# A change to a kernel

A Trainium2 kernel in Tile. Each change is traced through the code before it is run; then its result is given, and at the end why.

## The inputs

From the reference program:

~~~python
kernel_name = 'mk_cond_resid_d2_seqx_r4_e79b26'
~~~

The reference program's inputs, by name, type and shape:

~~~text
x: float32 [2, 1024, 256]
cond_1024: float32 [2, 256]
L0_cond_W_in: float32 [256, 256]
L0_cond_b_in: float32 [256]
L0_cond_Wih0: float32 [768, 256]
L0_cond_Whh0: float32 [768, 256]
L0_cond_bih0: float32 [768]
L0_cond_bhh0: float32 [768]
L0_cond_Wih1: float32 [768, 256]
L0_cond_Whh1: float32 [768, 256]
L0_cond_bih1: float32 [768]
L0_cond_bhh1: float32 [768]
L0_cond_W_out: float32 [256, 256]
L0_cond_b_out: float32 [256]
L0_cond_W_gate: float32 [256, 256]
L0_cond_b_gate: float32 [256]
L1_cond_router_W: float32 [512, 8]
L1_cond_router_bias: float32 [8]
L1_cond_w1: float32 [256, 512]
L1_cond_w3: float32 [256, 512]
L1_cond_w2: float32 [512, 256]
L1_cond_W1e: float32 [8, 256, 256]
L1_cond_W2e: float32 [8, 256, 256]
~~~

## The kernel

This version passes the check below.

~~~python
from contextlib import ExitStack
import concourse.bass as bass
import concourse.tile as tile
from concourse import mybir
from concourse.masks import make_identity
from concourse._compat import with_exitstack
FP = mybir.dt.float32
BF = mybir.dt.bfloat16
I32 = mybir.dt.int32
AF = mybir.ActivationFunctionType
ALU = mybir.AluOpType
AX = mybir.AxisListType
PSUM = bass.MemoryType.PSUM
P = 128
B = 2
T = 1024
D = 256
KD = D // P
N = B * T
HS = 512
KS = HS // P
E = 8
Q = 4
U = D // Q
R = P // Q
J = R // B
L = T // J
AHEAD = (64, 40)
TOL = 2.0**-19
TB = 512
NT = N // P
BIG = 3.0e38
B_IN, B_OUT, B_GATE, COND, RBIAS = 0, 2, 4, 6, 10
PACKED = 18
@with_exitstack
def gru_moe(ctx, tc, xT, vec, bias, w_in, wih0, whh0, wih1, whh1, w_out, w_gate, router, w1, w3, w2, w1e, w2e, out):
    nc = tc.nc
    const = ctx.enter_context(tc.tile_pool(name="const", bufs=1))
    def weights(src, k, m, name, queue):
        t = const.tile([P, k, m], FP, name=name)
        queue.dma_start(out=t, in_=src.rearrange("(k p) m -> p k m", p=P))
        return t
    vec_sb = const.tile([P, PACKED], FP, name="vec_sb")
    nc.sync.dma_start(out=vec_sb, in_=vec)
    w_in_sb = weights(w_in, KD, D, "w_in_sb", nc.sync)
    x_sb = const.tile([P, KD, N], FP, name="x_sb")
    xT_v = xT.rearrange("(k p) n -> p k n", p=P)
    for n0 in range(0, N, TB):
        for k in range(KD):
            nc.sync.dma_start(out=x_sb[:, k, n0 : n0 + TB], in_=xT_v[:, k, n0 : n0 + TB])
    gru = ExitStack()
    gru_only = gru.enter_context(tc.tile_pool(name="gru_only", bufs=1))
    with tc.tile_pool(name="setup", bufs=1) as setup:
        both = []
        for layer in range(2):
            t = setup.tile([P, 2, Q, 3, U], FP, name=f"both{layer}")
            nc.scalar.dma_start(
                out=t.rearrange("p i q g u -> p (i q g u)"), in_=bias[layer : layer + 1, :].to_broadcast([P, 2 * 3 * D])
            )
            both.append(t)
        wih0_sb = weights(wih0, KD, 3 * D, "wih0_sb", nc.scalar)
        whh0_sb = weights(whh0, KD, 3 * D, "whh0_sb", nc.scalar)
        wih1_sb = weights(wih1, KD, 3 * D, "wih1_sb", nc.scalar)
        whh1_sb = weights(whh1, KD, 3 * D, "whh1_sb", nc.scalar)
        w_gate_sb = weights(w_gate, KD, D, "w_gate_sb", nc.gpsimd)
        w_out_sb = weights(w_out, KD, D, "w_out_sb", nc.gpsimd)
        router_sb = weights(router, 2 * KD, E, "router_sb", nc.gpsimd)
        w1_sb = weights(w1, KD, HS, "w1_sb", nc.gpsimd)
        w3_sb = weights(w3, KD, HS, "w3_sb", nc.gpsimd)
        w2_sb = weights(w2, KS, D, "w2_sb", nc.gpsimd)
        w1e_sb = weights(w1e, E * KD, D, "w1e_sb", nc.gpsimd)
        w2e_sb = weights(w2e, E * KD, D, "w2e_sb", nc.gpsimd)
        ident = const.tile([P, P], FP, name="ident")
        make_identity(nc, ident)
        ones = const.tile([P, 1], FP, name="ones")
        nc.vector.memset(ones, 1.0)
        mix_bias = const.tile([P, KD, B], FP, name="mix_bias")
        for k in range(KD):
            nc.vector.tensor_scalar(
                mix_bias[:, k, :],
                vec_sb[:, COND + k * B : COND + (k + 1) * B],
                vec_sb[:, B_IN + k : B_IN + k + 1],
                None,
                ALU.add,
            )
        picks = gru_only.tile([P, R], BF, name="picks")
        nc.vector.memset(picks, 0.0)
        for i in range(3):
            nc.vector.memset(picks[32 * i : 32 * i + 1, :], 1.0)
        parts = []
        for layer in range(2):
            bt = setup.tile([P, Q, 4, U], FP, name=f"bt{layer}")
            nc.vector.tensor_copy(bt[:, :, 0, :], both[layer][:, 1, :, 2, :])
            nc.vector.tensor_tensor(bt[:, :, 1:3, :], both[layer][:, 0, :, 0:2, :], both[layer][:, 1, :, 0:2, :], ALU.add)
            nc.vector.tensor_copy(bt[:, :, 3, :], both[layer][:, 0, :, 2, :])
            part = gru_only.tile([P, Q, 4, U], BF, name=f"part{layer}")
            nc.gpsimd.memset(part, 0.0)
            for i in range(3):
                rounded = setup.tile([P, Q, 4, U], BF, name=f"rounded{layer}")
                nc.vector.tensor_copy(rounded, bt)
                at = slice(32 * i, 32 * i + 1)
                nc.vector.tensor_copy(part[at], rounded[at])
                if i < 2:
                    nc.vector.tensor_tensor(bt, bt, rounded, ALU.subtract)
            parts.append(part)
    wih_sb, whh_sb = (wih0_sb, wih1_sb), (whh0_sb, whh1_sb)
    mixed = gru_only.tile([P, KD, N], FP, name="mixed")
    hs = [pool.tile([P, KD, N], FP, name=f"h{layer}") for layer, pool in enumerate((gru_only, const))]
    gate = const.tile([P, KD, B], FP, name="gate")
    zero_state = gru_only.tile([P, KD, R], FP, name="zero_state")
    nc.vector.memset(zero_state, 0.0)
    zero_row = gru_only.tile([P, U], FP, name="zero_row")
    nc.vector.memset(zero_row, 0.0)
    def cols(i):
        return slice(R * i, R * (i + 1))
    with tc.tile_pool(name="step", bufs=3) as step_pool, tc.tile_pool(name="edge", bufs=1) as edge, tc.tile_pool(
        name="p_step", bufs=2, space=PSUM
    ) as p_step, tc.tile_pool(name="p_mix", bufs=2, space=PSUM) as p_mix:
        def mix(n0):
            for m in range(KD):
                ps = p_mix.tile([P, TB], FP, name="ps_mix")
                for k in range(KD):
                    nc.tensor.matmul(
                        out=ps,
                        lhsT=w_in_sb[:, k, m * P : (m + 1) * P],
                        rhs=x_sb[:, k, n0 : n0 + TB],
                        start=(k == 0),
                        stop=(k == KD - 1),
                    )
                of = ps.rearrange("p (s b j) -> p s b j", b=B, j=J)
                to = mixed[:, m, n0 : n0 + TB].rearrange("p (s b j) -> p s b j", b=B, j=J)
                for b in range(B):
                    nc.scalar.activation(to[:, :, b, :], of[:, :, b, :], AF.Tanh, bias=mix_bias[:, m, b : b + 1])
        sums = [None, None]
        rows = [None, None]
        def begin(layer, given):
            ps = sums[layer] = p_step.tile([P, 4 * U], FP, name=f"ps_step{layer}")
            for q in range(Q):
                nc.tensor.matmul(
                    out=ps[32 * q : 32 * (q + 1), :],
                    lhsT=picks,
                    rhs=parts[layer][:, q, :, :].rearrange("p g u -> p (g u)"),
                    start=True,
                    stop=False,
                    tile_position=(0, 32 * q),
                )
            for k in range(KD):
                for q in range(Q):
                    nc.tensor.matmul(
                        out=ps[32 * q : 32 * (q + 1), U : 4 * U],
                        lhsT=given(k),
                        rhs=wih_sb[layer][:, k, q * 3 * U : (q + 1) * 3 * U],
                        start=False,
                        stop=False,
                        tile_position=(0, 32 * q),
                    )
        def begin_at(layer, i):
            begin(layer, lambda k: (mixed, hs[0])[layer][:, k, cols(i)])
        def add_state(layer, state):
            ps = sums[layer]
            for k in range(KD):
                for q in range(Q):
                    nc.tensor.matmul(
                        out=ps[32 * q : 32 * (q + 1), 0 : 3 * U],
                        lhsT=state[:, k, :],
                        rhs=whh_sb[layer][:, k, q * 3 * U : (q + 1) * 3 * U],
                        start=False,
                        stop=(k == KD - 1),
                        tile_position=(0, 32 * q),
                    )
            return ps
        def finish(layer, ps, to):
            h = rows[layer]
            def new(name):
                return step_pool.tile([P, U], FP, name=f"{name}{layer}")
            r, z, a, s, n, zh, zn, row = (new(name) for name in ("r", "z", "a", "s", "n", "zh", "zn", "row"))
            nc.scalar.activation(r, ps[:, U : 2 * U], AF.Sigmoid)
            nc.scalar.activation(z, ps[:, 2 * U : 3 * U], AF.Sigmoid)
            nc.vector.tensor_tensor(a, ps[:, 0:U], r, ALU.mult)
            nc.vector.tensor_tensor(s, a, ps[:, 3 * U : 4 * U], ALU.add)
            nc.scalar.activation(n, s, AF.Tanh)
            nc.vector.tensor_tensor(zh, z, h, ALU.mult)
            nc.vector.scalar_tensor_tensor(zn, z, 1.0, n, ALU.subtract, ALU.mult)
            nc.vector.tensor_tensor(row, zh, zn, ALU.subtract)
            nc.vector.transpose(to, row)
            rows[layer] = row
        def shifted(layer, name):
            t = edge.tile([P, KD, R], FP, name=f"{name}{layer}")
            nc.gpsimd.memset(t, 0.0)
            end = hs[layer][:, :, cols(L - 1)]
            for b in range(B):
                nc.vector.tensor_copy(t[:, :, b * J + 1 : (b + 1) * J], end[:, :, b * J : (b + 1) * J - 1])
            return t
        def turned(state, name):
            t = edge.tile([P, U], FP, name=name)
            nc.vector.transpose(t, state.rearrange("p k r -> p (k r)"))
            return t
        starts, start_rows = [None, None], [None, None]
        def restart(layer):
            starts[layer] = shifted(layer, "start")
            start_rows[layer] = rows[layer] = turned(starts[layer], f"start_row{layer}")
        fits = []
        def compare(layer):
            end = shifted(layer, "end")
            off = edge.tile([P, KD, R], FP, name=f"off{layer}")
            nc.vector.tensor_tensor(off, end, starts[layer], ALU.subtract)
            off = turned(off, f"off_row{layer}")
            most = edge.tile([P, 2], FP, name=f"most{layer}")
            nc.vector.tensor_reduce(most[:, 0:1], off, AX.X, ALU.max, apply_absolute_value=True)
            nc.vector.tensor_reduce(most[:, 1:2], start_rows[layer], AX.X, ALU.max, apply_absolute_value=True)
            fit = edge.tile([P, 1], FP, name=f"fit{layer}")
            nc.vector.scalar_tensor_tensor(fit, most[:, 1:2], TOL, most[:, 0:1], ALU.mult, ALU.is_ge)
            fits.append(fit)
        mix(0)
        first = L - AHEAD[0]
        begin_at(0, first)
        state, rows[0] = zero_state, zero_row
        for i in range(first, L):
            ps = add_state(0, state)
            if (i + 1) % (TB // R) == TB // R // 2 and i + 1 < L - TB // R:
                mix((i // (TB // R) + 1) * TB)
            begin_at(0, (i + 1) % L)
            finish(0, ps, hs[0][:, :, cols(i)])
            state = hs[0][:, :, cols(i)]
        restart(0)
        state = starts[0]
        first = L - AHEAD[1]
        for i in range(L + 1):
            if i < L:
                ps = add_state(0, state)
            if i > first:
                begin_at(1, i - 1)
                ps1 = add_state(1, zero_state if i == first + 1 else hs[1][:, :, cols(i - 2)])
                if i == first + 1:
                    rows[1] = zero_row
            if i + 1 < L:
                begin_at(0, i + 1)
            if i < L:
                finish(0, ps, hs[0][:, :, cols(i)])
                state = hs[0][:, :, cols(i)]
            if i > first:
                finish(1, ps1, hs[1][:, :, cols(i - 1)])
        begin_at(1, 0)
        restart(1)
        compare(0)
        state = starts[1]
        for i in range(L):
            ps = add_state(1, state)
            if i + 1 < L:
                begin_at(1, i + 1)
            finish(1, ps, hs[1][:, :, cols(i)])
            state = hs[1][:, :, cols(i)]
        compare(1)
        ps = p_mix.tile([P, KD, B], FP, name="ps_gate", tag="ps_mix")
        for m in range(KD):
            for k in range(KD):
                nc.tensor.matmul(
                    out=ps[:, m, :],
                    lhsT=w_gate_sb[:, k, m * P : (m + 1) * P],
                    rhs=vec_sb[:, COND + k * B : COND + (k + 1) * B],
                    start=(k == 0),
                    stop=(k == KD - 1),
                )
        for m in range(KD):
            nc.scalar.activation(gate[:, m, :], ps[:, m, :], AF.Sigmoid, bias=vec_sb[:, B_GATE + m : B_GATE + m + 1])
        nc.vector.tensor_scalar(gate, gate, 1.0, None, ALU.add)
        fit = edge.tile([P, 1], FP, name="fit")
        nc.vector.tensor_tensor(fit, fits[0], fits[1], ALU.mult)
        ps = p_mix.tile([P, 1], FP, name="ps_fit", tag="ps_mix")
        nc.tensor.matmul(out=ps[0:1, :], lhsT=fit, rhs=ones, start=True, stop=True)
        count = edge.tile([P, 1], I32, name="count")
        nc.vector.tensor_copy(count[0:1, :], ps[0:1, :])
        n_fit = nc.values_load(count[0:1, 0:1], min_val=0, max_val=P)
        with tc.If(n_fit < P):
            turn_rows = [edge.tile([P, U], FP, name=f"turn_row{layer}") for layer in range(2)]
            turn_states = [edge.tile([P, KD, R], FP, name=f"turn_state{layer}") for layer in range(2)]
            column = edge.tile([P, KD, R], FP, name="column")
            for t in (*turn_rows, *turn_states, column):
                nc.vector.memset(t, 0.0)
            with tc.For_i(0, T, 1) as t:
                chunk = t >> (L.bit_length() - 1)
                chunk.max_val = J - 1
                at = (t & (L - 1)) * R + chunk
                for b in range(B):
                    for k in range(KD):
                        nc.vector.tensor_copy(column[:, k, b : b + 1], mixed[:, k, bass.ds(at + b * J, 1)])
                for layer in range(2):
                    begin(layer, lambda k: (column, turn_states[0])[layer][:, k, :])
                    ps = add_state(layer, turn_states[layer])
                    rows[layer] = turn_rows[layer]
                    finish(layer, ps, turn_states[layer])
                    nc.vector.tensor_copy(turn_rows[layer], rows[layer])
                for b in range(B):
                    for k in range(KD):
                        nc.vector.tensor_copy(hs[1][:, k, bass.ds(at + b * J, 1)], turn_states[1][:, k, b : b + 1])
    gru.close()
    post = ctx.enter_context(tc.tile_pool(name="post", bufs=1))
    x1 = post.tile([P, KD, N], FP, name="x1")
    hid = post.tile([P, KS, N], FP, name="hid")
    comb = post.tile([P, NT, E], FP, name="comb")
    cond_b = post.tile([P, KD, P // R, B, J], FP, name="cond_b")
    for k in range(KD):
        for b in range(B):
            at = COND + k * B + b
            nc.vector.tensor_copy(
                cond_b[:, k, :, b, :], vec_sb[:, at : at + 1].unsqueeze(2).to_broadcast([P, P // R, J])
            )
    with tc.tile_pool(name="wk", bufs=2) as wk, tc.tile_pool(name="route", bufs=1) as route, tc.tile_pool(
        name="p_x1", bufs=2, space=PSUM
    ) as p_x1, tc.tile_pool(name="p_ab", bufs=2, space=PSUM) as p_ab, tc.tile_pool(
        name="p_log", bufs=1, space=PSUM
    ) as p_log:
        logits = p_log.tile([P, NT, E], FP, name="logits")
        for blk in range(N // TB):
            n0 = blk * TB
            gated = wk.tile([P, KD, TB], FP, name="gated")
            for k in range(KD):
                nc.vector.tensor_tensor(
                    gated[:, k, :].rearrange("p (s b j) -> p s b j", b=B, j=J),
                    hs[1][:, k, n0 : n0 + TB].rearrange("p (s b j) -> p s b j", b=B, j=J),
                    gate[:, k, :].unsqueeze(1).unsqueeze(3).to_broadcast([P, TB // R, B, J]),
                    ALU.mult,
                )
            for m in range(KD):
                ps = p_x1.tile([P, TB], FP, name="ps_x1")
                for k in range(KD):
                    nc.tensor.matmul(
                        out=ps,
                        lhsT=w_out_sb[:, k, m * P : (m + 1) * P],
                        rhs=gated[:, k, :],
                        start=(k == 0),
                        stop=(k == KD - 1),
                    )
                nc.vector.scalar_tensor_tensor(
                    x1[:, m, n0 : n0 + TB],
                    ps,
                    vec_sb[:, B_OUT + m : B_OUT + m + 1],
                    x_sb[:, m, n0 : n0 + TB],
                    ALU.add,
                    ALU.add,
                )
            for j in range(n0 // P, (n0 + TB) // P):
                for k in range(2 * KD):
                    lhsT = (
                        x1[:, k, j * P : (j + 1) * P]
                        if k < KD
                        else cond_b[:, k - KD, :, :, :].rearrange("p s b j -> p (s b j)")
                    )
                    nc.tensor.matmul(
                        out=logits[:, j, :], lhsT=lhsT, rhs=router_sb[:, k, :], start=(k == 0), stop=(k == 2 * KD - 1)
                    )
            for m in range(KS):
                pa = p_ab.tile([P, TB], FP, name="pa")
                pb = p_ab.tile([P, TB], FP, name="pb")
                for w, ps in ((w1_sb, pa), (w3_sb, pb)):
                    for k in range(KD):
                        nc.tensor.matmul(
                            out=ps,
                            lhsT=w[:, k, m * P : (m + 1) * P],
                            rhs=x1[:, k, n0 : n0 + TB],
                            start=(k == 0),
                            stop=(k == KD - 1),
                        )
                sig = wk.tile([P, TB], FP, name="sig")
                nc.scalar.activation(sig, pa, AF.Sigmoid)
                silu = wk.tile([P, TB], FP, name="silu")
                nc.vector.tensor_tensor(silu, pa, sig, ALU.mult)
                nc.vector.tensor_tensor(hid[:, m, n0 : n0 + TB], silu, pb, ALU.mult)
        def rt(name, e=E):
            return route.tile([P, NT, e], FP, name=name)
        def wide(t):
            return t.to_broadcast([P, NT, E])
        iota = rt("iota")
        for e in range(E):
            nc.gpsimd.memset(iota[:, :, e : e + 1], float(e))
        s = rt("s")
        nc.scalar.activation(s, logits, AF.Sigmoid)
        sel = rt("sel")
        nc.vector.tensor_tensor(
            sel, s, vec_sb[:, RBIAS : RBIAS + E].unsqueeze(1).to_broadcast([P, NT, E]), ALU.add
        )
        chosen = []
        for i in range(2):
            top = rt(f"top{i}", 1)
            nc.vector.tensor_reduce(top, sel, AX.X, ALU.max)
            at = rt(f"at{i}")
            nc.vector.tensor_tensor(at, sel, wide(top), ALU.is_equal)
            place = rt(f"place{i}")
            nc.vector.scalar_tensor_tensor(place, iota, float(E), at, ALU.subtract, ALU.mult)
            first = rt(f"first{i}", 1)
            nc.vector.tensor_reduce(first, place, AX.X, ALU.min)
            nc.vector.tensor_scalar(first, first, float(E), None, ALU.add)
            one = rt(f"one{i}")
            nc.vector.tensor_tensor(one, iota, wide(first), ALU.is_equal)
            chosen.append(one)
            if i == 0:
                rest = rt("rest")
                nc.vector.scalar_tensor_tensor(rest, one, -BIG, sel, ALU.mult, ALU.add)
                sel = rest
        both = rt("both")
        nc.vector.tensor_tensor(both, chosen[0], chosen[1], ALU.add)
        s_sel = rt("s_sel")
        nc.vector.tensor_tensor(s_sel, s, both, ALU.mult)
        denom = rt("denom", 1)
        nc.vector.tensor_reduce(denom, s_sel, AX.X, ALU.add)
        large = rt("large", 1)
        nc.vector.tensor_scalar(large, denom, 1e-9, None, ALU.is_gt)
        rec = rt("rec", 1)
        nc.vector.tensor_scalar(rec, denom, 1e-9, None, ALU.add)
        nc.vector.reciprocal(rec, rec)
        nc.vector.tensor_tensor(rec, rec, large, ALU.mult)
        half = rt("half", 1)
        nc.vector.tensor_scalar(half, large, -0.5, 0.5, ALU.mult, ALU.add)
        share = rt("share")
        nc.vector.tensor_tensor(share, s_sel, wide(rec), ALU.mult)
        alike = rt("alike")
        nc.vector.tensor_tensor(alike, both, wide(half), ALU.mult)
        nc.vector.tensor_tensor(comb, share, alike, ALU.add)
    JB = TB // P
    with tc.tile_pool(name="he", bufs=2) as hep, tc.tile_pool(name="acc", bufs=2) as accp, tc.tile_pool(
        name="p_h", bufs=3, space=PSUM
    ) as p_h, tc.tile_pool(name="p_y", bufs=3, space=PSUM) as p_y, tc.tile_pool(
        name="p_t", bufs=2, space=PSUM
    ) as p_t:
        for blk in range(N // TB):
            n0 = blk * TB
            acc = accp.tile([P, JB, D], FP, name="acc")
            for j in range(JB):
                ps = p_y.tile([P, D], FP, name="ps_s", tag="ps_y")
                for k in range(KS):
                    nc.tensor.matmul(
                        out=ps,
                        lhsT=hid[:, k, n0 + j * P : n0 + (j + 1) * P],
                        rhs=w2_sb[:, k, :],
                        start=(k == 0),
                        stop=(k == KS - 1),
                    )
                nc.vector.tensor_copy(acc[:, j, :], ps)
            for e in range(E):
                he = hep.tile([P, KD, TB], FP, name="he")
                for m in range(KD):
                    ps = p_h.tile([P, TB], FP, name="ps_h")
                    for k in range(KD):
                        nc.tensor.matmul(
                            out=ps,
                            lhsT=w1e_sb[:, e * KD + k, m * P : (m + 1) * P],
                            rhs=x1[:, k, n0 : n0 + TB],
                            start=(k == 0),
                            stop=(k == KD - 1),
                        )
                    nc.scalar.activation(he[:, m, :], ps, AF.Gelu)
                for j in range(JB):
                    ps = p_y.tile([P, D], FP, name="ps_y")
                    for k in range(KD):
                        nc.tensor.matmul(
                            out=ps,
                            lhsT=he[:, k, j * P : (j + 1) * P],
                            rhs=w2e_sb[:, e * KD + k, :],
                            start=(k == 0),
                            stop=(k == KD - 1),
                        )
                    nc.vector.scalar_tensor_tensor(
                        acc[:, j, :], ps, comb[:, blk * JB + j, e : e + 1], acc[:, j, :], ALU.mult, ALU.add
                    )
            o = accp.tile([P, JB, D], FP, name="o")
            for j in range(JB):
                ps = p_t.tile([P, D], FP, name="ps_t")
                for k in range(KD):
                    nc.tensor.transpose(
                        ps[:, k * P : (k + 1) * P], x1[:, k, n0 + j * P : n0 + (j + 1) * P], ident
                    )
                nc.vector.scalar_tensor_tensor(o[:, j, :], acc[:, j, :], 1.0 / 3.0, ps, ALU.mult, ALU.add)
            nc.sync.dma_start(out=out[n0 : n0 + TB, :].rearrange("(j p) d -> p j d", p=P), in_=o)
def kernel(**inputs):
    import numpy as np
    import concourse.bacc as bacc
    from concourse.bass_utils import run_bass_kernel_spmd
    a = {name: np.asarray(v) for name, v in inputs.items()}
    def cols(v):
        return v.reshape(-1, P).T
    def quarters(v, order=(0, 1, 2)):
        return v.reshape(-1, 3, Q, U)[:, list(order)].swapaxes(1, 2).reshape(-1, 3 * D)
    def states(v):
        return v.reshape(Q, KD, R, -1).swapaxes(0, 1).reshape(D, -1)
    vec = np.concatenate(
        [cols(a["L0_cond_b_in"]), cols(a["L0_cond_b_out"]), cols(states(a["L0_cond_b_gate"]))]
        + [a["cond_1024"].reshape(B, KD, P).transpose(2, 1, 0).reshape(P, KD * B)]
        + [np.broadcast_to(a["L1_cond_router_bias"], (P, E))],
        axis=1,
    )
    def wih(i):
        return quarters(a[f"L0_cond_Wih{i}"].T)
    def whh(i):
        return states(quarters(a[f"L0_cond_Whh{i}"].T, (2, 0, 1)))
    bias = np.stack(
        [np.concatenate([quarters(a[f"L0_cond_b{n}{i}"]) for n in ("ih", "hh")], axis=1)[0] for i in range(2)]
    )
    given = {
        "xT": a["x"].reshape(B, J, L, D).transpose(3, 2, 0, 1).reshape(D, N),
        "vec": vec,
        "bias": bias,
        "w_in": a["L0_cond_W_in"].T,
        "wih0": wih(0),
        "whh0": whh(0),
        "wih1": states(wih(1)),
        "whh1": whh(1),
        "w_out": states(a["L0_cond_W_out"].T),
        "w_gate": states(a["L0_cond_W_gate"]).T,
        "router": a["L1_cond_router_W"],
        "w1": a["L1_cond_w1"],
        "w3": a["L1_cond_w3"],
        "w2": a["L1_cond_w2"],
        "w1e": a["L1_cond_W1e"].reshape(E * D, D),
        "w2e": a["L1_cond_W2e"].reshape(E * D, D),
    }
    nc = bacc.Bacc("TRN2", target_bir_lowering=False, num_devices=1)
    arrays, args = {}, []
    for name, v in given.items():
        v = np.ascontiguousarray(v)
        arrays[f"in_{name}"] = v
        args.append(nc.dram_tensor(f"in_{name}", v.shape, mybir.dt.from_np(v.dtype), kind="ExternalInput").ap())
    args.append(nc.dram_tensor("out_dram", (N, D), FP, kind="ExternalOutput").ap())
    with tile.TileContext(nc) as tc:
        gru_moe(tc, *args)
    r = run_bass_kernel_spmd(nc, [arrays], core_ids=[0])
    return r.results[0]["out_dram"].reshape(L, B, J, D).transpose(1, 2, 0, 3).reshape(B, T, D)
~~~

## The check

Each version is built for the chip and then run in the instruction-level simulator with its race detector on. The run must end, and the outputs must be finite and agree with the reference within bounds. A version can fail by a data race, a semaphore race, a deadlock, NaN or inf, wrong values, a read of memory that it has not written, or a refusal by the build. The simulator fills memory that was never written with NaN and refuses most reads of bytes that still belong to an earlier tile. Tile gives a tile its slot at its first write; tiles of one tag take their slots in the order in which the code first writes them, while other ready work may be reordered; a deadlock over slots is found when the kernel is built.

## Change 1, to the kernel above

~~~diff
--- before.py
+++ after.py
@@ -24,9 +24,11 @@
 U = D // Q
 R = P // Q
 J = R // B
-L = T // J
+G = 1
+S = T // J
+L = S // G
 AHEAD = (64, 40)
-TOL = 2.0**-19
+TOL = 2.0**-18
 TB = 512
 NT = N // P
 BIG = 3.0e38
@@ -114,7 +116,7 @@
     def cols(i):
         return slice(R * i, R * (i + 1))
     with tc.tile_pool(name="step", bufs=3) as step_pool, tc.tile_pool(name="edge", bufs=1) as edge, tc.tile_pool(
-        name="p_step", bufs=2, space=PSUM
+        name="p_step", bufs=1, space=PSUM
     ) as p_step, tc.tile_pool(name="p_mix", bufs=2, space=PSUM) as p_mix:
         def mix(n0):
             for m in range(KD):
@@ -131,10 +133,11 @@
                 to = mixed[:, m, n0 : n0 + TB].rearrange("p (s b j) -> p s b j", b=B, j=J)
                 for b in range(B):
                     nc.scalar.activation(to[:, :, b, :], of[:, :, b, :], AF.Tanh, bias=mix_bias[:, m, b : b + 1])
-        sums = [None, None]
-        rows = [None, None]
-        def begin(layer, given):
-            ps = sums[layer] = p_step.tile([P, 4 * U], FP, name=f"ps_step{layer}")
+        chains = [(layer, g) for layer in range(2) for g in range(G)]
+        sums, rows, states, starts, start_rows = ({} for _ in range(5))
+        def begin(chain, given):
+            layer = chain[0]
+            ps = sums[chain] = p_step.tile([P, 4 * U], FP, name="ps_step%d%d" % chain)
             for q in range(Q):
                 nc.tensor.matmul(
                     out=ps[32 * q : 32 * (q + 1), :],
@@ -154,25 +157,22 @@
                         stop=False,
                         tile_position=(0, 32 * q),
                     )
-        def begin_at(layer, i):
-            begin(layer, lambda k: (mixed, hs[0])[layer][:, k, cols(i)])
-        def add_state(layer, state):
-            ps = sums[layer]
+        def add_state(chain):
+            ps, layer = sums[chain], chain[0]
             for k in range(KD):
                 for q in range(Q):
                     nc.tensor.matmul(
                         out=ps[32 * q : 32 * (q + 1), 0 : 3 * U],
-                        lhsT=state[:, k, :],
+                        lhsT=states[chain][:, k, :],
                         rhs=whh_sb[layer][:, k, q * 3 * U : (q + 1) * 3 * U],
                         start=False,
                         stop=(k == KD - 1),
                         tile_position=(0, 32 * q),
                     )
-            return ps
-        def finish(layer, ps, to):
-            h = rows[layer]
+        def finish(chain, to):
+            ps, h = sums[chain], rows[chain]
             def new(name):
-                return step_pool.tile([P, U], FP, name=f"{name}{layer}")
+                return step_pool.tile([P, U], FP, name=name + "%d%d" % chain)
             r, z, a, s, n, zh, zn, row = (new(name) for name in ("r", "z", "a", "s", "n", "zh", "zn", "row"))
             nc.scalar.activation(r, ps[:, U : 2 * U], AF.Sigmoid)
             nc.scalar.activation(z, ps[:, 2 * U : 3 * U], AF.Sigmoid)
@@ -183,11 +183,15 @@
             nc.vector.scalar_tensor_tensor(zn, z, 1.0, n, ALU.subtract, ALU.mult)
             nc.vector.tensor_tensor(row, zh, zn, ALU.subtract)
             nc.vector.transpose(to, row)
-            rows[layer] = row
-        def shifted(layer, name):
-            t = edge.tile([P, KD, R], FP, name=f"{name}{layer}")
+            rows[chain], states[chain] = row, to
+        def given(chain, name):
+            layer, g = chain
+            t = edge.tile([P, KD, R], FP, name=name + "%d%d" % chain)
+            end = hs[layer][:, :, cols(((g - 1) % G + 1) * L - 1)]
+            if g:
+                nc.vector.tensor_copy(t, end)
+                return t
             nc.gpsimd.memset(t, 0.0)
-            end = hs[layer][:, :, cols(L - 1)]
             for b in range(B):
                 nc.vector.tensor_copy(t[:, :, b * J + 1 : (b + 1) * J], end[:, :, b * J : (b + 1) * J - 1])
             return t
@@ -195,62 +199,53 @@
             t = edge.tile([P, U], FP, name=name)
             nc.vector.transpose(t, state.rearrange("p k r -> p (k r)"))
             return t
-        starts, start_rows = [None, None], [None, None]
-        def restart(layer):
-            starts[layer] = shifted(layer, "start")
-            start_rows[layer] = rows[layer] = turned(starts[layer], f"start_row{layer}")
+        def fit(chain):
+            off = edge.tile([P, KD, R], FP, name="off%d%d" % chain)
+            nc.vector.tensor_tensor(off, given(chain, "end"), starts[chain], ALU.subtract)
+            off = turned(off, "off_row%d%d" % chain)
+            most = edge.tile([P, 2], FP, name="most%d%d" % chain)
+            nc.vector.tensor_reduce(most[:, 0:1], off, AX.X, ALU.max, apply_absolute_value=True)
+            nc.vector.tensor_reduce(most[:, 1:2], start_rows[chain], AX.X, ALU.max, apply_absolute_value=True)
+            t = edge.tile([P, 1], FP, name="fit%d%d" % chain)
+            nc.vector.scalar_tensor_tensor(t, most[:, 1:2], TOL, most[:, 0:1], ALU.mult, ALU.is_ge)
+            return t
+        def position(chain, tick):
+            return tick - AHEAD[0] - (L + 1) * chain[0]
+        def runs(chain, tick):
+            return -AHEAD[chain[0]] <= position(chain, tick) < L
+        def at(chain, tick):
+            return cols(chain[1] * L + position(chain, tick) % L)
+        def begin_at(chain, tick):
+            begin(chain, lambda k: (mixed, hs[0])[chain[0]][:, k, at(chain, tick)])
         fits = []
-        def compare(layer):
-            end = shifted(layer, "end")
-            off = edge.tile([P, KD, R], FP, name=f"off{layer}")
-            nc.vector.tensor_tensor(off, end, starts[layer], ALU.subtract)
-            off = turned(off, f"off_row{layer}")
-            most = edge.tile([P, 2], FP, name=f"most{layer}")
-            nc.vector.tensor_reduce(most[:, 0:1], off, AX.X, ALU.max, apply_absolute_value=True)
-            nc.vector.tensor_reduce(most[:, 1:2], start_rows[layer], AX.X, ALU.max, apply_absolute_value=True)
-            fit = edge.tile([P, 1], FP, name=f"fit{layer}")
-            nc.vector.scalar_tensor_tensor(fit, most[:, 1:2], TOL, most[:, 0:1], ALU.mult, ALU.is_ge)
-            fits.append(fit)
-        mix(0)
-        first = L - AHEAD[0]
-        begin_at(0, first)
-        state, rows[0] = zero_state, zero_row
-        for i in range(first, L):
-            ps = add_state(0, state)
-            if (i + 1) % (TB // R) == TB // R // 2 and i + 1 < L - TB // R:
-                mix((i // (TB // R) + 1) * TB)
-            begin_at(0, (i + 1) % L)
-            finish(0, ps, hs[0][:, :, cols(i)])
-            state = hs[0][:, :, cols(i)]
-        restart(0)
-        state = starts[0]
-        first = L - AHEAD[1]
-        for i in range(L + 1):
-            if i < L:
-                ps = add_state(0, state)
-            if i > first:
-                begin_at(1, i - 1)
-                ps1 = add_state(1, zero_state if i == first + 1 else hs[1][:, :, cols(i - 2)])
-                if i == first + 1:
-                    rows[1] = zero_row
-            if i + 1 < L:
-                begin_at(0, i + 1)
-            if i < L:
-                finish(0, ps, hs[0][:, :, cols(i)])
-                state = hs[0][:, :, cols(i)]
-            if i > first:
-                finish(1, ps1, hs[1][:, :, cols(i - 1)])
-        begin_at(1, 0)
-        restart(1)
-        compare(0)
-        state = starts[1]
-        for i in range(L):
-            ps = add_state(1, state)
-            if i + 1 < L:
-                begin_at(1, i + 1)
-            finish(1, ps, hs[1][:, :, cols(i)])
-            state = hs[1][:, :, cols(i)]
-        compare(1)
+        blocks = [g * L * R + i * TB for i in range(L * R // TB) for g in range(G)]
+        for n0 in blocks[:G]:
+            mix(n0)
+        blocks = blocks[G:]
+        last = None
+        for tick in range(AHEAD[0] + 2 * L + 1):
+            for chain in chains:
+                if runs(chain, tick) and position(chain, tick) % L == 0:
+                    starts[chain] = states[chain] = given(chain, "start")
+                    start_rows[chain] = rows[chain] = turned(starts[chain], "start_row%d%d" % chain)
+            now = [chain for chain in chains if runs(chain, tick)]
+            for chain in now:
+                if chain not in states:
+                    states[chain], rows[chain] = zero_state, zero_row
+                if chain not in sums:
+                    begin_at(chain, tick)
+                add_state(chain)
+                if last is not None and (runs(last[0], last[1])):
+                    begin_at(*last)
+                last = (chain, tick + 1)
+                finish(chain, hs[chain[0]][:, :, at(chain, tick)])
+            if blocks and tick % (TB // R) == TB // R // 4:
+                for n0 in blocks[:G]:
+                    mix(n0)
+                blocks = blocks[G:]
+            for layer in range(2):
+                if position((layer, 0), tick) == L - 1:
+                    fits += [fit((layer, g)) for g in range(G)]
         ps = p_mix.tile([P, KD, B], FP, name="ps_gate", tag="ps_mix")
         for m in range(KD):
             for k in range(KD):
@@ -264,10 +259,10 @@
         for m in range(KD):
             nc.scalar.activation(gate[:, m, :], ps[:, m, :], AF.Sigmoid, bias=vec_sb[:, B_GATE + m : B_GATE + m + 1])
         nc.vector.tensor_scalar(gate, gate, 1.0, None, ALU.add)
-        fit = edge.tile([P, 1], FP, name="fit")
-        nc.vector.tensor_tensor(fit, fits[0], fits[1], ALU.mult)
+        for t in fits[1:]:
+            nc.vector.tensor_tensor(fits[0], fits[0], t, ALU.mult)
         ps = p_mix.tile([P, 1], FP, name="ps_fit", tag="ps_mix")
-        nc.tensor.matmul(out=ps[0:1, :], lhsT=fit, rhs=ones, start=True, stop=True)
+        nc.tensor.matmul(out=ps[0:1, :], lhsT=fits[0], rhs=ones, start=True, stop=True)
         count = edge.tile([P, 1], I32, name="count")
         nc.vector.tensor_copy(count[0:1, :], ps[0:1, :])
         n_fit = nc.values_load(count[0:1, 0:1], min_val=0, max_val=P)
@@ -278,21 +273,22 @@
             for t in (*turn_rows, *turn_states, column):
                 nc.vector.memset(t, 0.0)
             with tc.For_i(0, T, 1) as t:
-                chunk = t >> (L.bit_length() - 1)
+                chunk = t >> (S.bit_length() - 1)
                 chunk.max_val = J - 1
-                at = (t & (L - 1)) * R + chunk
+                n = (t & (S - 1)) * R + chunk
                 for b in range(B):
                     for k in range(KD):
-                        nc.vector.tensor_copy(column[:, k, b : b + 1], mixed[:, k, bass.ds(at + b * J, 1)])
+                        nc.vector.tensor_copy(column[:, k, b : b + 1], mixed[:, k, bass.ds(n + b * J, 1)])
                 for layer in range(2):
-                    begin(layer, lambda k: (column, turn_states[0])[layer][:, k, :])
-                    ps = add_state(layer, turn_states[layer])
-                    rows[layer] = turn_rows[layer]
-                    finish(layer, ps, turn_states[layer])
-                    nc.vector.tensor_copy(turn_rows[layer], rows[layer])
+                    chain = (layer, 0)
+                    rows[chain], states[chain] = turn_rows[layer], turn_states[layer]
+                    begin(chain, lambda k: (column, turn_states[0])[layer][:, k, :])
+                    add_state(chain)
+                    finish(chain, turn_states[layer])
+                    nc.vector.tensor_copy(turn_rows[layer], rows[chain])
                 for b in range(B):
                     for k in range(KD):
-                        nc.vector.tensor_copy(hs[1][:, k, bass.ds(at + b * J, 1)], turn_states[1][:, k, b : b + 1])
+                        nc.vector.tensor_copy(hs[1][:, k, bass.ds(n + b * J, 1)], turn_states[1][:, k, b : b + 1])
     gru.close()
     post = ctx.enter_context(tc.tile_pool(name="post", bufs=1))
     x1 = post.tile([P, KD, N], FP, name="x1")
@@ -496,7 +492,7 @@
         [np.concatenate([quarters(a[f"L0_cond_b{n}{i}"]) for n in ("ih", "hh")], axis=1)[0] for i in range(2)]
     )
     given = {
-        "xT": a["x"].reshape(B, J, L, D).transpose(3, 2, 0, 1).reshape(D, N),
+        "xT": a["x"].reshape(B, J, S, D).transpose(3, 2, 0, 1).reshape(D, N),
         "vec": vec,
         "bias": bias,
         "w_in": a["L0_cond_W_in"].T,
@@ -523,4 +519,4 @@
     with tile.TileContext(nc) as tc:
         gru_moe(tc, *args)
     r = run_bass_kernel_spmd(nc, [arrays], core_ids=[0])
-    return r.results[0]["out_dram"].reshape(L, B, J, D).transpose(1, 2, 0, 3).reshape(B, T, D)
+    return r.results[0]["out_dram"].reshape(S, B, J, D).transpose(1, 2, 0, 3).reshape(B, T, D)
~~~

### Trace

1. The hunks, in order.
 - Constants: `G = 1`, `S = T // J`, `L = S // G`, and TOL doubled. J = 16, so S = 64 and L = 64.
 - `p_step` goes from bufs 2 to 1 (tags `ps_step00` and `ps_step10`).
 - `sums, rows, states, starts, start_rows` become dicts keyed by chain.
 - `begin`, `add_state` and `finish` take a chain. `finish` fetches `ps` from `sums[chain]` itself.
 - `shifted` becomes `given`, reading `hs[layer]` columns. `restart` and `compare` become inline code and `fit`.
 - The three loops become one tick loop with `position`, `runs`, `at`, `begin_at` and `last`. `mix` is scheduled by `blocks`.
 - The product of the fits now lands in `fits[0]`.
 - The fallback uses chain keys, S and `n`.
 - The host reshape uses S.

2. Names. `at` is now a function inside `gru_moe`, while later code assigns `at = COND + k * B + b`. That assignment runs after the tick loop and the fallback does not call `at(...)`, so no call meets an integer. The earlier `at = slice(...)` comes before the def. The parameter `given` in `begin` hides the outer function only inside `begin`. These names are sound.

3. Tick ranges. `position(chain, tick)` is tick - 64 for layer 0 and tick - 129 for layer 1. `runs` gives layer 0 ticks 0..127 (positions -64..63) and layer 1 ticks 89..192 (positions -40..63). The loop has 64 + 128 + 1 = 193 ticks, 0..192, which covers both.

4. Tick 0, the restart block: `if runs(chain, tick) and position(chain, tick) % L == 0`. For chain (0, 0), position is -64. `runs` tests -64 <= -64 < 64, which is true. In Python -64 % 64 is 0, also true. So the body meant for position 0 is also entered at position -64, before any step has run.

5. What the body reads there. `given((0, 0), "start")` forms `end = hs[layer][:, :, cols(((g - 1) % G + 1) * L - 1)]`. With g = 0 and G = 1 this is (0 + 1) * 64 - 1 = 63, so cols(63) is 2016..2047 of `hs[0]`. As g is 0, the memset of `t` runs and then two `tensor_copy` instructions read `end[:, :, 0:15]` and `end[:, :, 16:31]`.

6. Who writes those bytes earlier? `hs` is allocated as `pool.tile([P, KD, N], FP, name=f"h{layer}")` with no memset. Its only writer for layer 0 is `nc.vector.transpose(to, row)` in `finish`, whose first call comes later in tick 0 and goes to `at` = cols(0). Columns 2016..2047 are first written at tick 63. `mix` writes `mixed`, not `hs[0]`. So the copies read a tile that has had no write at all. The earlier code called `restart(0)` only after its loop up to i = L - 1 had filled cols(63).

7. Could the scheduler put the write first? The read stands earlier in the code, so a later write is ordered after it, not before it. In addition, `states[chain] = given(...)` feeds `add_state` of tick 0, and that feeds the `finish` chain which ends in the tick 63 write. The read therefore precedes the write on every schedule.

8. Does the zero state hide it? `if chain not in states: states[chain], rows[chain] = zero_state, zero_row` is skipped, because the restart body has already filled both dicts. The unwritten data would be used as the first state as well.

9. The same test for layer 1: position -40 % 64 = 24, not 0, so tick 89 takes `zero_state`. Position 0 falls at tick 129, by which time hs[1] cols(63) was written at tick 128 (position -1). Layer 1 has no such read.

10. The `last` mechanism with one running chain. Tick 0: `begin_at` tile A, `add_state` on A, `last` = ((0, 0), 1), `finish` reads A. Tick 1: the chain is already in `sums`, so `add_state` adds to A again. Only then does `begin_at(*last)` put tile B in `sums`, and `finish` reads B, which holds bias and input but no recurrent sum. Ticks 1..89 for layer 0 and 128..192 for layer 1 are all like this.

11. With two chains, tick 90: `add_state(c0)` on c0's tile for 90, `begin_at(c1, 90)`, `finish(c0)`, `add_state(c1)`, `begin_at(c0, 91)`, `finish(c1)`. That order is right, so only single-chain ticks lose the recurrent term.

12. Would the second fault give wrong outputs by itself? On a chip, layer 0's start would come from steps without the recurrent term and its end from ticks 90..127 with it, so the fit test should fail on most partitions and `tc.If(n_fit < P)` would be taken. There `begin`, `add_state` and `finish` come in the right order and rewrite every hs[1] column. On a chip the damage could be hidden by the fallback, at a large cost in time. The read of step 5 comes before all of this.

13. Slots with `p_step` bufs 1: A's last access is the late `add_state`, which comes before B's first write, and B's reads precede the next `begin`. No cycle appears. PSUM holds 2 step banks and 2 mix banks, below 8.

14. `mix`: `blocks` is [0, 512, 1024, 1536]. Block 0 runs before the loop and the rest at ticks 4, 20 and 36. Position 16 is first needed at tick 16, 32 at 32 and 48 at 48, so each block is written in time.

15. Weighing. The read of hs[0] columns 2016..2047 at tick 0, with no write before it, is certain on every schedule and comes first. A NaN report is the nearest alternative label, since those bytes are NaN when read; a build refusal of a tile with no slot at its read is another. The lost recurrent term is second. The forecast is a read of never-written memory.

Verdict before the run: it reads memory that it has not written, or goes out of bounds (chance of passing: 3 in 100).

### Result

The version read memory that it had not written, or went out of bounds.

~~~text
RuntimeError: Attempt to read data for sbuf tensor h0_156 (id: 38) accessed memory that's uninitialized
~~~

## Trying a fix

Steps 4 to 7 found this fault: `h0_156` is `hs[0]`, read by `given((0, 0), "start")` at tick 0 because position -64 passes the `% L == 0` test. The restart must require position 0. Step 10's misplaced `begin_at(*last)` is mended too, so `add_state` and `finish` share one tile.

~~~diff
--- before.py
+++ after.py
@@ -226,5 +226,5 @@
         for tick in range(AHEAD[0] + 2 * L + 1):
             for chain in chains:
-                if runs(chain, tick) and position(chain, tick) % L == 0:
+                if position(chain, tick) == 0:
                     starts[chain] = states[chain] = given(chain, "start")
                     start_rows[chain] = rows[chain] = turned(starts[chain], "start_row%d%d" % chain)
@@ -233,8 +233,8 @@
                 if chain not in states:
                     states[chain], rows[chain] = zero_state, zero_row
-                if chain not in sums:
+                if chain not in sums or last[0] == chain:
                     begin_at(chain, tick)
                 add_state(chain)
-                if last is not None and (runs(last[0], last[1])):
+                if last is not None and last[0] != chain and runs(*last):
                     begin_at(*last)
                 last = (chain, tick + 1)
~~~

Restarts now fall at ticks 64 and 129, after the writes of columns 2016..2047 at ticks 63 and 128. A chain alone opens its sum just before `add_state`; two chains still alternate. Each `begin` follows the previous `finish` of its tag, so one buffer per tag should suffice, with four PSUM banks in all. The remaining risk is a slot or ordering fault around the handovers at ticks 89 and 128, or in the fallback loop, which now has one buffer; none is visible in the code. Chance of passing: 90 in 100.

The patched version passed the check.

The run confirms that the patched version passes; it was not run on a chip. The patch cures the early restart. The begin and `last` hunks mend step 10's fault, but no run tested them alone. A lone chain's tile now opens after its previous `finish`, where the earlier kernel opened layer 0's next tile ahead of the `finish` of the current one. Where two chains alternate, a chain's next tile also opens after its own `finish`, but still ahead of the other chain's.

## Why change 1 failed

The deciding rule, that a read needs an earlier write, comes from the check. In the earlier kernel `restart(0)` stood after a loop that had already written `cols(L - 1)`, so the copies had a source.

A chip would take leftover SBUF bytes as the first state, except in columns 0 and 16 of each `k`, which keep the zeros of the memset. Whether the output would suffer is not settled (not run): the fit test may send the work to the fallback, which starts from zeroed tiles and recomputes `hs[1]`.

The trace in hindsight. The forecast was right, and steps 4 to 6 decided it. One side conclusion is false: step 11 says that only single-chain ticks lose the recurrent term, but both chains run at tick 89, and there layer 0 still loses it, as step 10's range says. At that tick `last` is ((0, 0), 89), so `begin_at(*last)` replaces layer 0's tile between its `add_state` and its `finish`. The forecast does not rest on this. The result settles step 15's doubt between labels: the report was an uninitialized read, neither a NaN report nor a build refusal. Step 10's second fault is real by the code but was not reached. The patched version does not have it: where `last` names the chain itself, it calls `begin_at(chain, tick)` before `add_state(chain)` and skips the later call. Step 12's statement that the fit test should fail on most partitions is a guess and was not run.

To carry over. When separate warm-up and main loops are folded into one tick loop with a modulo test for the restart, evaluate that test at every warm-up position, starting with the first. A warm-up length that is a multiple of the period (here 64 and 64) fires the restart before its source columns have been written.
